# A change to a kernel

A Trainium2 kernel in raw Bass. Each change is traced through the code before it is run; then its result is given, and at the end why.

## The inputs

From the reference program:

~~~python
kernel_name = 'mk_adaln_ffn_d1_seqx_r2_20b41e'
_drawn_inputs = setup_inputs
def setup_inputs(seed: int=0):
    np.random.seed(seed)
    _w = jnp.asarray
    def _rec_inputs():
        import jax
        import jax.numpy as jnp
        _rk = jax.random.key(seed)
        x = -0.000125 + 0.9999 * jax.random.normal(jax.random.fold_in(_rk, 1), (128, 128, 1024), jnp.float32)
        _lenS = 128 - jax.random.randint(jax.random.fold_in(_rk, 7), (128,), 0, max(1, 128 // 4) + 1, jnp.int32)
        _lenS2 = 128 - jax.random.randint(jax.random.fold_in(_rk, 8), (128,), 0, max(1, 128 // 4) + 1, jnp.int32)
        itok_B_0_7 = jax.random.randint(jax.random.fold_in(_rk, 11), (128,), 0, 8, jnp.int32)
        fside_8xS_0 = -0.00162727 + 0.0609077 * jax.random.normal(jax.random.fold_in(_rk, 12), (8, 128), jnp.float32)
        return (x, itok_B_0_7, fside_8xS_0)
    x, itok_B_0_7, fside_8xS_0 = _rec_inputs()
    def _L0_cond_setup():
        import jax, jax.numpy as jnp
        import numpy as np
        B, C, T = (64, 128, 1024)
        D, N = (128, 8)
        key = jax.random.key(seed)
        k_x, k_s, k_w, k_b = jax.random.split(key, 4)
        scale = 1.0 / np.sqrt(C)
        x = jax.random.normal(k_x, (B, C, T), dtype=jnp.float32)
        subjects = jax.random.randint(k_s, (B,), 0, N, dtype=jnp.int64)
        weights = jax.random.normal(k_w, (N, C, D), dtype=jnp.float32) * scale
        bias = jax.random.normal(k_b, (N, D), dtype=jnp.float32) * scale
        return {'x': x, 'subjects': subjects, 'weights': weights, 'bias': bias}
    _L0_cond_all = _L0_cond_setup()
    _L0_cond_in = {k: v for k, v in _L0_cond_all.items() if k in ('weights',)}
    del _L0_cond_all
    def _L0_ffn_setup():
        import jax, jax.numpy as jnp
        import numpy as np
        D_IN = 1024
        D_OUT = 1024
        EPS = 1e-05
        key = jax.random.key(seed)
        k_x, k_w = jax.random.split(key)
        x = jax.random.normal(k_x, (8, 1024, D_IN), dtype=jnp.float32)
        weight = jax.random.normal(k_w, (D_OUT, D_IN), dtype=jnp.float32)
        gamma = jnp.ones((D_OUT,), dtype=jnp.float32)
        beta = jnp.zeros((D_OUT,), dtype=jnp.float32)
        ln_weight = jnp.ones((D_IN,), dtype=jnp.float32)
        ln_bias = jnp.zeros((D_IN,), dtype=jnp.float32)
        return {'x': x, 'weight': weight, 'gamma': gamma, 'beta': beta, 'ln_weight': ln_weight, 'ln_bias': ln_bias}
    _L0_ffn_all = _L0_ffn_setup()
    _L0_ffn_in = {k: v for k, v in _L0_ffn_all.items() if k in ('weight', 'gamma', 'beta', 'ln_weight', 'ln_bias')}
    del _L0_ffn_all
    return {'x': x, 'itok_B_0_7': itok_B_0_7, 'fside_8xS_0': fside_8xS_0, 'L0_cond_weights': _L0_cond_in['weights'], 'L0_ffn_weight': _L0_ffn_in['weight'], 'L0_ffn_gamma': _L0_ffn_in['gamma'], 'L0_ffn_beta': _L0_ffn_in['beta'], 'L0_ffn_ln_weight': _L0_ffn_in['ln_weight'], 'L0_ffn_ln_bias': _L0_ffn_in['ln_bias']}
def setup_inputs(seed=0):
    import zlib
    import numpy as np
    out = dict(_drawn_inputs(seed))
    spreads = {'L0_ffn_gamma': (1.0, 0.2),
     'L0_ffn_beta': (0.0, 0.1),
     'L0_ffn_ln_weight': (1.0, 0.2),
     'L0_ffn_ln_bias': (0.0, 0.1)}
    factors = {}
    for name, (base, spread) in spreads.items():
        noise = np.random.default_rng([zlib.crc32(name.encode()), seed]).standard_normal(out[name].shape)
        drawn = base * np.exp(spread * noise) if base else spread * noise
        out[name] = jnp.asarray(drawn.astype(out[name].dtype))
    for name, factor in factors.items():
        out[name] = (out[name] * factor).astype(out[name].dtype)
    return out
~~~

## The kernel

This version passes the check below.

~~~python
import math
from contextlib import ExitStack
import numpy as np
import concourse.bass as bass
from concourse import mybir
B, C, T = 128, 128, 1024
S = 8
P = 128
K = T // P
HALF = 512
Q = 32
NQ = P // Q
EPS = 1e-5
UNROLL = 4
LATE = 8
def adaln_ffn(nc, x, subject, bias, cond_w, weight, gamma, beta, ln_w, ln_b, out):
    f32, f32r, bf16 = mybir.dt.float32, mybir.dt.float32r, mybir.dt.bfloat16
    ACT, ALU, AX = mybir.ActivationFunctionType, mybir.AluOpType, mybir.AxisListType
    ctx = ExitStack()
    with ctx:
        def sb(name, shape, dt=f32):
            return ctx.enter_context(nc.sbuf_tensor(name, shape, dt))
        def ps(name, shape, dt=f32):
            return ctx.enter_context(nc.psum_tensor(name, shape, dt))
        def sem(name):
            return ctx.enter_context(nc.semaphore(name))
        signT = sb("signT", [P, K, T], f32r)
        subj_w = sb("subj_w", [P, S, C])
        bias_dev = sb("bias_dev", [P, S, C])
        out_gain = sb("out_gain", [P, T])
        out_shift = sb("out_shift", [P, T])
        lnw_t = sb("lnw_t", [P, K])
        lnb_dot = sb("lnb_dot", [P, K])
        subj_id = sb("subj_id", [1, B], mybir.dt.int32)
        neg_half = sb("neg_half", [P, 1])
        ident = sb("ident", [P, P], bf16)
        w_max = sb("w_max", [P, K])
        w_max_row = sb("w_max_row", [P, 1])
        w_max_all = sb("w_max_all", [P, 1])
        w_rows = sb("w_rows", [P, K, T])
        w_sign = sb("w_sign", [P, K, T], bf16)
        xs = sb("xs", [P, UNROLL, T])
        xc = sb("xc", [P, 2, T])
        x_copy = sb("x_copy", [P, T])
        x_sum = sb("x_sum", [P, 2])
        x_mean_neg = sb("x_mean_neg", [P, 2])
        h = sb("h", [P, 2, T])
        hw = sb("hw", [P, 2, T])
        hi = sb("hi", [P, 2, T], f32r)
        lo = sb("lo", [P, 2, T], f32r)
        sq = sb("sq", [P, T])
        rstd = sb("rstd", [P, 2])
        scaled = sb("scaled", [P, T])
        ys = sb("ys", [P, 2, T])
        sq_turn = sb("sq_turn", [P, T // Q])
        sq_group = sb("sq_group", [P, NQ])
        sq_own = sb("sq_own", [P, NQ + 1])
        var_eps = sb("var_eps", [P, 1])
        w_max_rows = sb("w_max_rows", [P, P])
        gamma_col = sb("gamma_col", [P, K])
        beta_col = sb("beta_col", [P, K])
        shift_col = sb("shift_col", [P, K])
        lnb_row = w_rows[:, 0, :]
        lnb_signed = w_rows[:, 1, :]
        w_max_dram = nc.dram_tensor("w_max_dram", (P,), f32).ap()
        shift_dram = nc.dram_tensor("shift_dram", (T,), f32).ap()
        sq_dram = nc.dram_tensor("sq_dram", (NQ, Q, NQ), f32).ap()
        big_ps = ps("big_ps", [P, 2, T])
        h_ps = ps("h_ps", [P, T])
        turn_ps = [big_ps[:, n // 2, (n % 2) * HALF:(n % 2 + 1) * HALF].bitcast(bf16)
                   .rearrange("p (k o) -> p k o", k=K) for n in range(4)]
        x_loaded = [sem(f"x_loaded{n}") for n in range(UNROLL)]
        y_stored = [sem(f"y_stored{n}") for n in range(2)]
        w_loaded = [sem(f"w_loaded{n}") for n in range(K)]
        subj_w_loaded = sem("subj_w_loaded")
        bias_loaded = sem("bias_loaded")
        lnw_loaded = sem("lnw_loaded")
        lnb_loaded = sem("lnb_loaded")
        subj_id_loaded = sem("subj_id_loaded")
        gamma_loaded = sem("gamma_loaded")
        columns_loaded = sem("columns_loaded")
        const_made = sem("const_made")
        eps_made = sem("eps_made")
        signed = sem("signed")
        turned = sem("turned")
        kept = sem("kept")
        w_max_step = sem("w_max_step")
        w_max_put = sem("w_max_put")
        w_max_got = sem("w_max_got")
        w_max_done = sem("w_max_done")
        bias_step = sem("bias_step")
        gain_done = sem("gain_done")
        lnb_step = sem("lnb_step")
        shift_step = sem("shift_step")
        shift_put = sem("shift_put")
        shift_loaded = sem("shift_loaded")
        late_shifted = sem("late_shifted")
        summed = sem("summed")
        mean_done = sem("mean_done")
        centred = sem("centred")
        projected = sem("projected")
        h_done = sem("h_done")
        squared = sem("squared")
        hw_done = sem("hw_done")
        hi_done = sem("hi_done")
        lo_done = sem("lo_done")
        sq_turned = sem("sq_turned")
        sq_grouped = sem("sq_grouped")
        sq_put = sem("sq_put")
        own_free = sem("own_free")
        sq_got = sem("sq_got")
        var_done = sem("var_done")
        rstd_done = sem("rstd_done")
        big_done = sem("big_done")
        big_read = sem("big_read")
        shifted = sem("shifted")
        y_done = sem("y_done")
        last_half_done = sem("last_half_done")
        last_half_scaled = sem("last_half_scaled")
        last_half_y_done = sem("last_half_y_done")
        block = ctx.enter_context(nc.Block())
        @block.sync
        def _(sp):
            def load(b, slot):
                sp.dma_start(xs[:, slot, :], x[bass.ds(b, 1), :, :].rearrange("b c t -> c (b t)"))\
                  .then_inc(x_loaded[slot], 16)
            def store(b, buf):
                sp.wait_ge(y_done, b + 1)
                sp.dma_start(out[bass.ds(b, 1), :, :].rearrange("b c t -> c (b t)"), ys[:, buf, :])\
                  .then_inc(y_stored[buf], 16)
            def regroup_squares(b, first=False):
                sp.wait_ge(sq_grouped, b + 1)
                sp.dma_start(sq_dram.rearrange("g d q -> (g d) q"), sq_group[:]).then_inc(sq_put, 16)
                if not first:
                    sp.wait_ge(var_done, b)
                    sp.sem_inc(own_free, 1)
                sp.wait_ge(sq_put, 16 * (b + 1))
                for q in range(NQ):
                    sp.dma_start(sq_own[q * Q:(q + 1) * Q, 0:NQ], sq_dram[:, :, q].rearrange("g d -> d g"),
                                 allow_slow_non_contiguous=True).then_inc(sq_got, 16)
            def load_weights(j):
                sp.dma_start(w_rows[:, j, :], weight[j * P:(j + 1) * P, :]).then_inc(w_loaded[j], 16)
            load_weights(0)
            load_weights(1)
            load(0, 0)
            sp.dma_start(subj_w[:], cond_w.rearrange("s c d -> c s d")).then_inc(subj_w_loaded, 16)
            sp.dma_start(bias_dev[:], bias.rearrange("s d -> (s d)").partition_broadcast(P)
                         .rearrange("p (s d) -> p s d", s=S)).then_inc(bias_loaded, 16)
            for j in range(2, K):
                load_weights(j)
            load(1, 1)
            sp.dma_start(out_gain[:], gamma.partition_broadcast(P)).then_inc(gamma_loaded, 16)
            load(2, 2)
            load(3, 3)
            sp.wait_ge(w_max_step, 1)
            sp.wait_ge(signed, 1)
            sp.dma_start(lnb_row, ln_b.partition_broadcast(P)).then_inc(lnb_loaded, 16)
            sp.wait_ge(eps_made, 1)
            regroup_squares(0, first=True)
            sp.wait_ge(w_max_step, K + 1)
            sp.dma_start(w_max_dram.rearrange("(p a) -> p a", a=1), w_max_row[:]).then_inc(w_max_put, 16)
            sp.wait_ge(w_max_put, 16)
            sp.dma_start(w_max_rows[:], w_max_dram.partition_broadcast(P)).then_inc(w_max_got, 16)
            regroup_squares(1)
            def turn_around(b, slot):
                store(b, slot % 2)
                load(b + UNROLL, slot)
                regroup_squares(b + 2)
            for b in range(LATE):
                turn_around(b, b % UNROLL)
                if b == 5:
                    sp.wait_ge(shift_step, 2)
                    sp.dma_start(shift_dram.rearrange("(k p) -> p k", p=P), shift_col[:],
                                 allow_slow_non_contiguous=True).then_inc(shift_put, 16)
                if b == 6:
                    sp.wait_ge(shift_put, 16)
                    sp.dma_start(out_shift[:], shift_dram.partition_broadcast(P)).then_inc(shift_loaded, 16)
            with sp.Fori(LATE // UNROLL, B // UNROLL - 1) as g:
                for u in range(UNROLL):
                    turn_around(UNROLL * g + u, u)
            for b in range(B - UNROLL, B - 1):
                store(b, b % 2)
                if b + 2 < B:
                    regroup_squares(b + 2)
            for n, o in enumerate((0, HALF)):
                sp.wait_ge(last_half_y_done, n + 1)
                sp.dma_start(out[B - 1, :, o:o + HALF], ys[:, 1, o:o + HALF]).then_inc(y_stored[1], 16)
            sp.wait_ge(y_stored[0], 16 * (B // 2))
            sp.wait_ge(y_stored[1], 16 * (B // 2 + 1))
        @block.scalar
        def _(act):
            act.dma_start(subj_id[:], subject.rearrange("(a n) -> a n", a=1)).then_inc(subj_id_loaded, 16)
            act.dma_start(lnw_t[:], ln_w.rearrange("(k p) -> p k", p=P), allow_slow_non_contiguous=True)\
               .then_inc(lnw_loaded, 16)
            act.dma_start(gamma_col[:], gamma.rearrange("(k p) -> p k", p=P), allow_slow_non_contiguous=True)\
               .then_inc(columns_loaded, 16)
            act.dma_start(beta_col[:], beta.rearrange("(k p) -> p k", p=P), allow_slow_non_contiguous=True)\
               .then_inc(columns_loaded, 16)
            def centre(b, u, loads, steady):
                par = u % 2
                act.wait_ge(x_loaded[u % UNROLL], 16 * loads)
                nc.scalar.activation(x_copy[:], xs[:, u % UNROLL, :], ACT.Copy,
                                     accum_out=x_sum[:, par:par + 1]).then_inc(summed, 1)
                act.wait_ge(summed, b + 1)
                nc.scalar.activation(x_mean_neg[:, par:par + 1], x_sum[:, par:par + 1], ACT.Copy,
                                     scale=-1.0 / T).then_inc(mean_done, 1)
                act.wait_ge(mean_done, b + 1)
                if steady:
                    act.wait_ge(projected, b - 1)
                nc.scalar.activation(xc[:, par, :], xs[:, u % UNROLL, :], ACT.Identity,
                                     bias=x_mean_neg[:, par:par + 1]).then_inc(centred, 1)
            def high_part(b, par, steady):
                act.wait_ge(hw_done, b + 1)
                if steady:
                    act.wait_ge(big_done, b - 1)
                nc.scalar.activation(hi[:, par, :], hw[:, par, :], ACT.Copy).then_inc(hi_done, 1)
            def square(b, par, first=False):
                if not first:
                    act.wait_ge(sq_turned, b)
                nc.scalar.activation(sq[:], h[:, par, :], ACT.Square, scale=1.0 / math.sqrt(T))\
                  .then_inc(squared, 1)
            def scale_and_square(b, par, steady):
                act.wait_ge(h_done, b + 1)
                if steady:
                    act.wait_ge(lo_done, b - 1)
                for k in range(K):
                    last = nc.scalar.activation(hw[:, par, k * P:(k + 1) * P],
                                                h[:, par, k * P:(k + 1) * P],
                                                ACT.Copy, scale=lnw_t[:, k:k + 1])
                last.then_inc(hw_done, 1)
                high_part(b, par, steady)
                square(b, par)
            def sign(j):
                act.wait_ge(w_loaded[j], 16)
                nc.scalar.activation(w_sign[:, j, :], w_rows[:, j, :], ACT.Sign).then_inc(signed, 1)
            sign(0)
            sign(1)
            centre(0, 0, 1, False)
            for j in range(2, 7):
                sign(j)
            high_part(0, 0, False)
            sign(7)
            centre(1, 1, 1, False)
            square(0, 0, first=True)
            def window(i, u, loads, steady):
                centre(i + 2, u + 2, loads + (u + 2) // UNROLL, steady or i + 2 >= 2)
                scale_and_square(i + 1, (u + 1) % 2, steady or i + 1 >= 2)
            for i in range(UNROLL):
                window(i, i, 1, False)
            with act.Fori(1, B // UNROLL - 1) as g:
                for u in range(UNROLL):
                    window(UNROLL * g + u, u, g + 1, True)
            for u in range(UNROLL):
                i = B - UNROLL + u
                if i + 2 < B:
                    centre(i + 2, u + 2, B // UNROLL, True)
                if i + 1 < B:
                    scale_and_square(i + 1, (u + 1) % 2, True)
        @block.tensor
        def _(pe):
            def project(b, par, first=False):
                s = pe.value_load(subj_id[0:1, bass.ds(b, 1)], min_val=0, max_val=S - 1)
                pe.wait_ge(centred, b + 1)
                if not first:
                    pe.wait_ge(h_done, b)
                for k in range(K):
                    last = nc.tensor.matmul(h_ps[:, k * P:(k + 1) * P], xc[:, par, k * P:(k + 1) * P],
                                            subj_w[:, bass.ds(s, 1), :].rearrange("c a d -> c (a d)"),
                                            start=True, stop=True)
                last.then_inc(projected, 1)
            def large_product(b, par, steady):
                pe.wait_ge(hi_done, b + 1)
                pe.wait_ge(lo_done, b + 1)
                if steady:
                    pe.wait_ge(big_read, b - 1)
                for k in range(K):
                    for part in (hi, lo):
                        for o in (0, HALF):
                            last = product_step(par, k, part, o)
                last.then_inc(big_done, 1)
            def first_large_product():
                pe.wait_ge(hi_done, 1)
                pe.wait_ge(lo_done, 1)
                for o in (0, HALF):
                    pe.wait_ge(kept, 5 if o == 0 else K)
                    for k in range(K):
                        for part in (hi, lo):
                            last = product_step(0, k, part, o)
                        if o == 0 and k == 3:
                            project(1, 1)
                last.then_inc(big_done, 1)
            def product_step(par, k, part, o):
                return nc.tensor.matmul(big_ps[:, par, o:o + HALF], part[:, par, k * P:(k + 1) * P],
                                        signT[:, k, o:o + HALF], start=(k == 0 and part is hi),
                                        stop=(k == K - 1 and part is lo))
            def last_large_product(b, par):
                pe.wait_ge(hi_done, b + 1)
                pe.wait_ge(lo_done, b + 1)
                pe.wait_ge(big_read, b - 1)
                for o in (0, HALF):
                    for k in range(K):
                        for part in (hi, lo):
                            last = product_step(par, k, part, o)
                    last.then_inc(last_half_done, 1)
            pe.wait_ge(const_made, 3)
            def turn(j):
                pe.wait_ge(signed, j + 1)
                if j >= 4:
                    pe.wait_ge(kept, j - 3)
                for k in range(K):
                    last = nc.tensor.transpose(turn_ps[j % 4][:, k, :], w_sign[:, j, k * P:(k + 1) * P],
                                               ident[:])
                last.then_inc(turned, 1)
            turn(0)
            turn(1)
            pe.wait_ge(subj_id_loaded, 16)
            pe.wait_ge(subj_w_loaded, 16)
            project(0, 0, first=True)
            for j in range(2, K):
                turn(j)
            first_large_product()
            def window(i, u, steady):
                project(i + 1, (u + 1) % 2)
                large_product(i, u % 2, steady)
            for i in range(1, UNROLL):
                window(i, i, i >= 2)
            with pe.Fori(1, B // UNROLL - 1) as g:
                for u in range(UNROLL):
                    window(UNROLL * g + u, u, True)
            for u in range(UNROLL):
                i = B - UNROLL + u
                if i + 1 < B:
                    project(i + 1, (u + 1) % 2)
                if i + 1 < B:
                    large_product(i, u % 2, True)
                else:
                    last_large_product(i, u % 2)
        @block.vector
        def _(dve):
            def scale_product(b, u):
                par = u % 2
                dve.wait_ge(big_done, b + 1)
                dve.wait_ge(rstd_done, b + 1)
                nc.vector.scalar_tensor_tensor(scaled[:], big_ps[:, par, :], rstd[:, par:par + 1],
                                               out_gain[:], ALU.mult, ALU.mult).then_inc(big_read, 1)
            def add_x(b, u, stores, late):
                dve.wait_ge(big_read, b + 1)
                if late:
                    dve.wait_ge(shifted, b - (LATE - 1))
                if stores is not None:
                    dve.wait_ge(y_stored[u % 2], 16 * stores)
                nc.vector.tensor_tensor(ys[:, u % 2, :], scaled[:], xs[:, u % UNROLL, :], ALU.add)\
                  .then_inc(y_done, 1)
            def take_h(b, u, steady):
                par = u % 2
                s = dve.value_load(subj_id[0:1, bass.ds(b, 1)], min_val=0, max_val=S - 1)
                dve.wait_ge(projected, b + 1)
                if steady:
                    dve.wait_ge(squared, b - 1)
                    dve.wait_ge(hw_done, b - 1)
                nc.vector.tensor_tensor(h[:, par, :].rearrange("p (k d) -> p k d", k=K),
                                        h_ps[:].rearrange("p (k d) -> p k d", k=K),
                                        bias_dev[:, bass.ds(s, 1), :].broadcast_to([P, K, C]),
                                        ALU.add).then_inc(h_done, 1)
            def shift_x(b, u):
                dve.wait_ge(centred, b + 1)
                nc.vector.tensor_tensor(xs[:, u % UNROLL, :], xs[:, u % UNROLL, :], out_shift[:],
                                        ALU.add).then_inc(shifted, 1)
            def low_part(b, par, steady):
                dve.wait_ge(hi_done, b + 1)
                if steady:
                    dve.wait_ge(big_done, b - 1)
                else:
                    dve.wait_ge(lo_done, b)
                nc.vector.tensor_tensor(lo[:, par, :], hw[:, par, :], hi[:, par, :].bitcast(f32),
                                        ALU.subtract).then_inc(lo_done, 1)
            def sum_partitions(b, first=False):
                dve.wait_ge(squared, b + 1)
                nc.vector.tensor_reduce(sq_turn[:], sq[:].rearrange("p (n d) -> p n d", d=Q),
                                        AX.X, ALU.add, apply_transpose=True).then_inc(sq_turned, 1)
                dve.wait_ge(sq_turned, b + 1)
                if not first:
                    dve.wait_ge(sq_put, 16 * b)
                nc.vector.tensor_reduce(sq_group[:], sq_turn[:].rearrange("p (k q) -> p q k", k=K),
                                        AX.X, ALU.add).then_inc(sq_grouped, 1)
            def variance(b, first=False):
                dve.wait_ge(sq_got, 16 * NQ * (b + 1))
                if not first:
                    dve.wait_ge(rstd_done, b)
                nc.vector.tensor_reduce(var_eps[:], sq_own[:], AX.X, ALU.add).then_inc(var_done, 1)
            def keep(j):
                dve.wait_ge(turned, j + 1)
                nc.vector.tensor_copy(signT[:, :, j * P:(j + 1) * P], turn_ps[j % 4])\
                  .then_inc(kept, 1)
            def block_max(j):
                dve.wait_ge(w_loaded[j], 16)
                nc.vector.tensor_reduce(w_max[:, j:j + 1], w_rows[:, j, :], AX.X, ALU.max,
                                        apply_absolute_value=True).then_inc(w_max_step, 1)
            block_max(0)
            keep(0)
            block_max(1)
            keep(1)
            dve.wait_ge(bias_loaded, 16)
            nc.vector.tensor_scalar(h[:, 1, :], bias_dev[:].rearrange("p s d -> p (s d)"), float(T),
                                    1.0 / T, ALU.mult, ALU.mult).then_inc(bias_step, 1)
            dve.wait_ge(bias_step, 1)
            nc.vector.tensor_tensor(bias_dev[:].rearrange("p s d -> p (s d)"),
                                    bias_dev[:].rearrange("p s d -> p (s d)"), h[:, 1, :],
                                    ALU.subtract).then_inc(bias_step, 1)
            dve.wait_ge(bias_step, 2)
            dve.wait_ge(subj_id_loaded, 16)
            block_max(2)
            take_h(0, 0, False)
            for j in range(2, K):
                keep(j)
            block_max(3)
            sum_partitions(0, first=True)
            block_max(4)
            take_h(1, 1, False)
            block_max(5)
            block_max(6)
            block_max(7)
            dve.wait_ge(w_max_step, K)
            nc.vector.tensor_reduce(w_max_row[:], w_max[:], AX.X, ALU.max).then_inc(w_max_step, 1)
            low_part(1, 1, False)
            sum_partitions(1)
            variance(0, first=True)
            def make_gain():
                dve.wait_ge(w_max_got, 16)
                nc.vector.tensor_reduce(w_max_all[:], w_max_rows[:], AX.X, ALU.max).then_inc(w_max_done, 1)
                dve.wait_ge(gamma_loaded, 16)
                dve.wait_ge(w_max_done, 1)
                nc.vector.tensor_scalar(out_gain[:], out_gain[:], w_max_all[:, 0:1], None, ALU.mult)\
                  .then_inc(gain_done, 1)
                dve.wait_ge(gain_done, 1)
            def dot_with_lnb(j):
                dve.wait_ge(signed, K)
                dve.wait_ge(lnb_loaded, 16)
                if j:
                    dve.wait_ge(lnb_step, j)
                nc.vector.scalar_tensor_tensor(lnb_signed, w_sign[:, j, :], 1.0, lnb_row,
                                               ALU.mult, ALU.mult, accum_out=lnb_dot[:, j:j + 1])\
                  .then_inc(lnb_step, 1)
            def make_shift():
                dve.wait_ge(columns_loaded, 32)
                dve.wait_ge(lnb_step, K)
                nc.vector.scalar_tensor_tensor(shift_col[:], lnb_dot[:], w_max_all[:, 0:1], gamma_col[:],
                                               ALU.mult, ALU.mult).then_inc(shift_step, 1)
                dve.wait_ge(shift_step, 1)
                nc.vector.tensor_tensor(shift_col[:], shift_col[:], beta_col[:], ALU.add)\
                  .then_inc(shift_step, 1)
            def finish(b, u, stores, late):
                if late:
                    shift_x(b, u)
                add_x(b, u, stores, late)
            take_h(2, 2, True)
            make_gain()
            scale_product(0, 0)
            finish(0, 0, None, False)
            variance(1)
            low_part(2, 0, True)
            sum_partitions(2)
            def window(i, u, stores, late):
                scale_product(i - 1, u - 1)
                take_h(i + 1, u + 1, True)
                finish(i - 1, u - 1, stores, late)
                variance(i)
                low_part(i + 1, (u + 1) % 2, True)
                sum_partitions(i + 1)
            for i in range(2, LATE + 1):
                window(i, i, (i - 1) // 2 if i >= 3 else None, False)
                if i <= 5:
                    dot_with_lnb(2 * i - 4)
                    dot_with_lnb(2 * i - 3)
                if i == 5:
                    make_shift()
            dve.wait_ge(shift_loaded, 16)
            with dve.Fori(LATE // UNROLL, B // UNROLL - 1) as g:
                for u in range(1, UNROLL + 1):
                    window(UNROLL * g + u, u, (UNROLL // 2) * g + (u - 1) // 2, True)
            for i in range(B - UNROLL + 1, B):
                scale_product(i - 1, i - 1)
                if i + 1 < B:
                    take_h(i + 1, i + 1, True)
                finish(i - 1, i - 1, (i - 1) // 2, True)
                variance(i)
                if i + 1 < B:
                    low_part(i + 1, (i + 1) % 2, True)
                    sum_partitions(i + 1)
            shift_x(B - 1, B - 1)
            dve.wait_ge(rstd_done, B)
            dve.wait_ge(shifted, B - LATE)
            dve.wait_ge(y_stored[1], 16 * (B // 2 - 1))
            for n, o in enumerate((0, HALF)):
                cols = slice(o, o + HALF)
                dve.wait_ge(last_half_done, n + 1)
                nc.vector.scalar_tensor_tensor(scaled[:, cols], big_ps[:, 1, cols], rstd[:, 1:2],
                                               out_gain[:, cols], ALU.mult, ALU.mult)\
                  .then_inc(last_half_scaled, 1)
                dve.wait_ge(last_half_scaled, n + 1)
                nc.vector.tensor_tensor(ys[:, 1, cols], scaled[:, cols], xs[:, UNROLL - 1, cols],
                                        ALU.add).then_inc(last_half_y_done, 1)
        @block.gpsimd
        def _(pool):
            nc.gpsimd.memset(neg_half[:], -0.5).then_inc(const_made, 1)
            nc.gpsimd.memset(ident[:], 0.0).then_inc(const_made, 1)
            pool.wait_ge(const_made, 2)
            nc.gpsimd.affine_select(out=ident[:], in_=ident[:], compare_op=ALU.not_equal, fill=1.0,
                                    base=0, pattern=[[-1, P]], channel_multiplier=1)\
              .then_inc(const_made, 1)
            nc.gpsimd.memset(sq_own[:, NQ:], EPS).then_inc(eps_made, 1)
            pool.wait_ge(lnw_loaded, 16)
            pool.wait_ge(h_done, 1)
            nc.gpsimd.tensor_tensor(hw[:, 0, :].rearrange("p (k d) -> p k d", k=K),
                                    h[:, 0, :].rearrange("p (k d) -> p k d", k=K),
                                    lnw_t[:].rearrange("p (k a) -> p k a", a=1).broadcast_to([P, K, P]),
                                    ALU.mult).then_inc(hw_done, 1)
            pool.wait_ge(hi_done, 1)
            pool.wait_ge(hw_done, 1)
            nc.gpsimd.tensor_tensor(lo[:, 0, :], hw[:, 0, :], hi[:, 0, :].bitcast(f32), ALU.subtract)\
              .then_inc(lo_done, 1)
            def inverse_deviation(b, par, steady):
                pool.wait_ge(var_done, b + 1)
                if steady:
                    pool.wait_ge(big_read, b - 1)
                nc.gpsimd.tensor_tensor(rstd[:, par:par + 1], var_eps[:], neg_half[:],
                                        ALU.pow).then_inc(rstd_done, 1)
            def shift_late(b):
                pool.wait_ge(shift_loaded, 16)
                pool.wait_ge(y_stored[b % 2], 16 * (b // 2 + 1))
                pool.dma_start(out[b, :, :], out_shift[:], accum_op=ALU.add).then_inc(late_shifted, 16)
            for b in range(2 * LATE + 4):
                inverse_deviation(b, b % 2, b >= 2)
                if LATE + 3 <= b < 2 * LATE + 3:
                    shift_late(b - (LATE + 3))
            with pool.Fori(LATE + 2, B // 2) as g:
                for par in range(2):
                    inverse_deviation(2 * g + par, par, True)
            pool.wait_ge(late_shifted, 16 * LATE)
_INS = ["x", "itok_B_0_7", "fside_8xS_0", "L0_cond_weights", "L0_ffn_weight", "L0_ffn_gamma",
        "L0_ffn_beta", "L0_ffn_ln_weight", "L0_ffn_ln_bias"]
def kernel(**inputs):
    import concourse.bacc as bacc
    from concourse.bass_utils import run_bass_kernel_spmd
    nc = bacc.Bacc("TRN2", target_bir_lowering=False, num_devices=1)
    arrays, aps = {}, []
    for name in _INS:
        a = np.ascontiguousarray(inputs[name])
        arrays[f"in_{name}"] = a
        aps.append(nc.dram_tensor(f"in_{name}", a.shape, mybir.dt.from_np(a.dtype),
                                  kind="ExternalInput").ap())
    aps.append(nc.dram_tensor("out_0", (B, C, T), mybir.dt.float32, kind="ExternalOutput").ap())
    adaln_ffn(nc, *aps)
    result = run_bass_kernel_spmd(nc, [arrays], core_ids=[0])
    return result.results[0]["out_0"]
~~~

## The check

Each version is built for the chip and then run in the instruction-level simulator with its race detector on. The run must end, and the outputs must be finite and agree with the reference within bounds. A version can fail by a data race, a semaphore race, a deadlock, NaN or inf, wrong values, a read of memory that it has not written, or a refusal by the build. The simulator fills memory that was never written with NaN and refuses most reads of bytes that still belong to an earlier tile.

## Change 1, to the kernel above

~~~diff
--- before.py
+++ after.py
@@ -30,7 +30,7 @@
         out_gain = sb("out_gain", [P, T])
         out_shift = sb("out_shift", [P, T])
         lnw_t = sb("lnw_t", [P, K])
-        lnb_dot = sb("lnb_dot", [P, K])
+        w_max_pairs = sb("w_max_pairs", [P, K // 2])
         subj_id = sb("subj_id", [1, B], mybir.dt.int32)
         neg_half = sb("neg_half", [P, 1])
         ident = sb("ident", [P, P], bf16)
@@ -56,14 +56,16 @@
         sq_group = sb("sq_group", [P, NQ])
         sq_own = sb("sq_own", [P, NQ + 1])
         var_eps = sb("var_eps", [P, 1])
-        w_max_rows = sb("w_max_rows", [P, P])
-        gamma_col = sb("gamma_col", [P, K])
-        beta_col = sb("beta_col", [P, K])
-        shift_col = sb("shift_col", [P, K])
+        lnb_dot = sb("lnb_dot", [P, Q])
+        lnb_turn = sb("lnb_turn", [P, Q])
         lnb_row = w_rows[:, 0, :]
         lnb_signed = w_rows[:, 1, :]
-        w_max_dram = nc.dram_tensor("w_max_dram", (P,), f32).ap()
-        shift_dram = nc.dram_tensor("shift_dram", (T,), f32).ap()
+        beta_row = w_rows[:, 2, :]
+        w_max_rows = w_rows[:, 3, 0:P * K // 2]
+        bias_row = ys[0:1, 0, :]
+        one_row = ys[0:1, 1, 0:P]
+        w_max_dram = nc.dram_tensor("w_max_dram", (P * K // 2,), f32).ap()
+        lnb_dram = nc.dram_tensor("lnb_dram", (K, NQ, Q), f32).ap()
         sq_dram = nc.dram_tensor("sq_dram", (NQ, Q, NQ), f32).ap()
         big_ps = ps("big_ps", [P, 2, T])
         h_ps = ps("h_ps", [P, T])
@@ -78,7 +80,9 @@
         lnb_loaded = sem("lnb_loaded")
         subj_id_loaded = sem("subj_id_loaded")
         gamma_loaded = sem("gamma_loaded")
-        columns_loaded = sem("columns_loaded")
+        beta_loaded = sem("beta_loaded")
+        one_made = sem("one_made")
+        bias_spread = sem("bias_spread")
         const_made = sem("const_made")
         eps_made = sem("eps_made")
         signed = sem("signed")
@@ -90,10 +94,11 @@
         w_max_done = sem("w_max_done")
         bias_step = sem("bias_step")
         gain_done = sem("gain_done")
+        lnb_cleared = sem("lnb_cleared")
         lnb_step = sem("lnb_step")
         shift_step = sem("shift_step")
-        shift_put = sem("shift_put")
-        shift_loaded = sem("shift_loaded")
+        lnb_put = sem("lnb_put")
+        lnb_got = sem("lnb_got")
         late_shifted = sem("late_shifted")
         summed = sem("summed")
         mean_done = sem("mean_done")
@@ -144,8 +149,6 @@
             load_weights(1)
             load(0, 0)
             sp.dma_start(subj_w[:], cond_w.rearrange("s c d -> c s d")).then_inc(subj_w_loaded, 16)
-            sp.dma_start(bias_dev[:], bias.rearrange("s d -> (s d)").partition_broadcast(P)
-                         .rearrange("p (s d) -> p s d", s=S)).then_inc(bias_loaded, 16)
             for j in range(2, K):
                 load_weights(j)
             load(1, 1)
@@ -155,12 +158,16 @@
             sp.wait_ge(w_max_step, 1)
             sp.wait_ge(signed, 1)
             sp.dma_start(lnb_row, ln_b.partition_broadcast(P)).then_inc(lnb_loaded, 16)
+            sp.wait_ge(w_max_step, 3)
+            sp.wait_ge(signed, 3)
+            sp.dma_start(beta_row, beta.partition_broadcast(P)).then_inc(beta_loaded, 16)
             sp.wait_ge(eps_made, 1)
             regroup_squares(0, first=True)
             sp.wait_ge(w_max_step, K + 1)
-            sp.dma_start(w_max_dram.rearrange("(p a) -> p a", a=1), w_max_row[:]).then_inc(w_max_put, 16)
+            sp.dma_start(w_max_dram.rearrange("(p a) -> p a", p=P), w_max_pairs[:]).then_inc(w_max_put, 16)
             sp.wait_ge(w_max_put, 16)
-            sp.dma_start(w_max_rows[:], w_max_dram.partition_broadcast(P)).then_inc(w_max_got, 16)
+            sp.wait_ge(signed, 4)
+            sp.dma_start(w_max_rows, w_max_dram.partition_broadcast(P)).then_inc(w_max_got, 16)
             regroup_squares(1)
             def turn_around(b, slot):
                 store(b, slot % 2)
@@ -168,13 +175,12 @@
                 regroup_squares(b + 2)
             for b in range(LATE):
                 turn_around(b, b % UNROLL)
-                if b == 5:
-                    sp.wait_ge(shift_step, 2)
-                    sp.dma_start(shift_dram.rearrange("(k p) -> p k", p=P), shift_col[:],
-                                 allow_slow_non_contiguous=True).then_inc(shift_put, 16)
-                if b == 6:
-                    sp.wait_ge(shift_put, 16)
-                    sp.dma_start(out_shift[:], shift_dram.partition_broadcast(P)).then_inc(shift_loaded, 16)
+                if b == 4:
+                    sp.wait_ge(lnb_step, K + 1)
+                    for q in range(NQ):
+                        sp.dma_start(lnb_dram[:, q, :], lnb_turn[q * Q:q * Q + K, :]).then_inc(lnb_put, 16)
+                    sp.wait_ge(lnb_put, 16 * NQ)
+                    sp.dma_start(out_shift[:], lnb_dram.rearrange("k q d -> (k q d)").partition_broadcast(P))                      .then_inc(lnb_got, 16)
             with sp.Fori(LATE // UNROLL, B // UNROLL - 1) as g:
                 for u in range(UNROLL):
                     turn_around(UNROLL * g + u, u)
@@ -189,13 +195,10 @@
             sp.wait_ge(y_stored[1], 16 * (B // 2 + 1))
         @block.scalar
         def _(act):
+            act.dma_start(bias_row, bias.rearrange("(a s) d -> a (s d)", a=1)).then_inc(bias_loaded, 16)
             act.dma_start(subj_id[:], subject.rearrange("(a n) -> a n", a=1)).then_inc(subj_id_loaded, 16)
             act.dma_start(lnw_t[:], ln_w.rearrange("(k p) -> p k", p=P), allow_slow_non_contiguous=True)\
                .then_inc(lnw_loaded, 16)
-            act.dma_start(gamma_col[:], gamma.rearrange("(k p) -> p k", p=P), allow_slow_non_contiguous=True)\
-               .then_inc(columns_loaded, 16)
-            act.dma_start(beta_col[:], beta.rearrange("(k p) -> p k", p=P), allow_slow_non_contiguous=True)\
-               .then_inc(columns_loaded, 16)
             def centre(b, u, loads, steady):
                 par = u % 2
                 act.wait_ge(x_loaded[u % UNROLL], 16 * loads)
@@ -311,8 +314,15 @@
                     last = nc.tensor.transpose(turn_ps[j % 4][:, k, :], w_sign[:, j, k * P:(k + 1) * P],
                                                ident[:])
                 last.then_inc(turned, 1)
+            pe.wait_ge(one_made, 1)
+            pe.wait_ge(bias_loaded, 16)
+            for o in (0, HALF):
+                last = nc.tensor.matmul(h_ps[:, o:o + HALF], one_row, bias_row[:, o:o + HALF],
+                                        start=True, stop=True)
+            last.then_inc(bias_spread, 1)
             turn(0)
             turn(1)
+            pe.wait_ge(bias_step, 2)
             pe.wait_ge(subj_id_loaded, 16)
             pe.wait_ge(subj_w_loaded, 16)
             project(0, 0, first=True)
@@ -396,23 +406,23 @@
                 dve.wait_ge(w_loaded[j], 16)
                 nc.vector.tensor_reduce(w_max[:, j:j + 1], w_rows[:, j, :], AX.X, ALU.max,
                                         apply_absolute_value=True).then_inc(w_max_step, 1)
+            nc.vector.memset(one_row, 1.0).then_inc(one_made, 1)
+            nc.vector.memset(lnb_dot[:], 0.0).then_inc(lnb_cleared, 1)
             block_max(0)
-            keep(0)
-            block_max(1)
-            keep(1)
-            dve.wait_ge(bias_loaded, 16)
-            nc.vector.tensor_scalar(h[:, 1, :], bias_dev[:].rearrange("p s d -> p (s d)"), float(T),
-                                    1.0 / T, ALU.mult, ALU.mult).then_inc(bias_step, 1)
+            dve.wait_ge(bias_spread, 1)
+            nc.vector.tensor_scalar(h[:, 1, :], h_ps[:], float(T), 1.0 / T, ALU.mult, ALU.mult)              .then_inc(bias_step, 1)
             dve.wait_ge(bias_step, 1)
-            nc.vector.tensor_tensor(bias_dev[:].rearrange("p s d -> p (s d)"),
-                                    bias_dev[:].rearrange("p s d -> p (s d)"), h[:, 1, :],
+            nc.vector.tensor_tensor(bias_dev[:].rearrange("p s d -> p (s d)"), h_ps[:], h[:, 1, :],
                                     ALU.subtract).then_inc(bias_step, 1)
             dve.wait_ge(bias_step, 2)
+            keep(0)
+            keep(1)
+            block_max(1)
             dve.wait_ge(subj_id_loaded, 16)
-            block_max(2)
             take_h(0, 0, False)
             for j in range(2, K):
                 keep(j)
+            block_max(2)
             block_max(3)
             sum_partitions(0, first=True)
             block_max(4)
@@ -421,13 +431,14 @@
             block_max(6)
             block_max(7)
             dve.wait_ge(w_max_step, K)
-            nc.vector.tensor_reduce(w_max_row[:], w_max[:], AX.X, ALU.max).then_inc(w_max_step, 1)
+            nc.vector.tensor_reduce(w_max_pairs[:], w_max[:].rearrange("p (a b) -> p a b", b=2),
+                                    AX.X, ALU.max).then_inc(w_max_step, 1)
             low_part(1, 1, False)
             sum_partitions(1)
             variance(0, first=True)
             def make_gain():
                 dve.wait_ge(w_max_got, 16)
-                nc.vector.tensor_reduce(w_max_all[:], w_max_rows[:], AX.X, ALU.max).then_inc(w_max_done, 1)
+                nc.vector.tensor_reduce(w_max_all[:], w_max_rows, AX.X, ALU.max).then_inc(w_max_done, 1)
                 dve.wait_ge(gamma_loaded, 16)
                 dve.wait_ge(w_max_done, 1)
                 nc.vector.tensor_scalar(out_gain[:], out_gain[:], w_max_all[:, 0:1], None, ALU.mult)\
@@ -436,58 +447,60 @@
             def dot_with_lnb(j):
                 dve.wait_ge(signed, K)
                 dve.wait_ge(lnb_loaded, 16)
+                dve.wait_ge(lnb_cleared, 1)
                 if j:
                     dve.wait_ge(lnb_step, j)
                 nc.vector.scalar_tensor_tensor(lnb_signed, w_sign[:, j, :], 1.0, lnb_row,
                                                ALU.mult, ALU.mult, accum_out=lnb_dot[:, j:j + 1])\
                   .then_inc(lnb_step, 1)
+            def turn_dots():
+                dve.wait_ge(lnb_step, K)
+                nc.vector.transpose(lnb_turn[:], lnb_dot[:]).then_inc(lnb_step, 1)
             def make_shift():
-                dve.wait_ge(columns_loaded, 32)
-                dve.wait_ge(lnb_step, K)
-                nc.vector.scalar_tensor_tensor(shift_col[:], lnb_dot[:], w_max_all[:, 0:1], gamma_col[:],
-                                               ALU.mult, ALU.mult).then_inc(shift_step, 1)
+                dve.wait_ge(lnb_got, 16)
+                nc.vector.tensor_tensor(out_shift[:], out_shift[:], out_gain[:], ALU.mult)                  .then_inc(shift_step, 1)
                 dve.wait_ge(shift_step, 1)
-                nc.vector.tensor_tensor(shift_col[:], shift_col[:], beta_col[:], ALU.add)\
-                  .then_inc(shift_step, 1)
-            def finish(b, u, stores, late):
-                if late:
-                    shift_x(b, u)
-                add_x(b, u, stores, late)
+                dve.wait_ge(beta_loaded, 16)
+                nc.vector.tensor_tensor(out_shift[:], out_shift[:], beta_row, ALU.add)                  .then_inc(shift_step, 1)
+                dve.wait_ge(shift_step, 2)
             take_h(2, 2, True)
             make_gain()
             scale_product(0, 0)
-            finish(0, 0, None, False)
+            add_x(0, 0, None, False)
             variance(1)
             low_part(2, 0, True)
             sum_partitions(2)
-            def window(i, u, stores, late):
+            def window(i, u, stores, late, shift):
                 scale_product(i - 1, u - 1)
                 take_h(i + 1, u + 1, True)
-                finish(i - 1, u - 1, stores, late)
+                add_x(i - 1, u - 1, stores, late)
                 variance(i)
+                if shift:
+                    shift_x(i + 1, u + 1)
                 low_part(i + 1, (u + 1) % 2, True)
                 sum_partitions(i + 1)
             for i in range(2, LATE + 1):
-                window(i, i, (i - 1) // 2 if i >= 3 else None, False)
+                if i == LATE - 1:
+                    make_shift()
+                window(i, i, (i - 1) // 2 if i >= 3 else None, False, i + 1 >= LATE)
                 if i <= 5:
                     dot_with_lnb(2 * i - 4)
                     dot_with_lnb(2 * i - 3)
                 if i == 5:
-                    make_shift()
-            dve.wait_ge(shift_loaded, 16)
+                    turn_dots()
             with dve.Fori(LATE // UNROLL, B // UNROLL - 1) as g:
                 for u in range(1, UNROLL + 1):
-                    window(UNROLL * g + u, u, (UNROLL // 2) * g + (u - 1) // 2, True)
+                    window(UNROLL * g + u, u, (UNROLL // 2) * g + (u - 1) // 2, True, True)
             for i in range(B - UNROLL + 1, B):
                 scale_product(i - 1, i - 1)
                 if i + 1 < B:
                     take_h(i + 1, i + 1, True)
-                finish(i - 1, i - 1, (i - 1) // 2, True)
+                add_x(i - 1, i - 1, (i - 1) // 2, True)
                 variance(i)
                 if i + 1 < B:
+                    shift_x(i + 1, i + 1)
                     low_part(i + 1, (i + 1) % 2, True)
                     sum_partitions(i + 1)
-            shift_x(B - 1, B - 1)
             dve.wait_ge(rstd_done, B)
             dve.wait_ge(shifted, B - LATE)
             dve.wait_ge(y_stored[1], 16 * (B // 2 - 1))
@@ -526,7 +539,7 @@
                 nc.gpsimd.tensor_tensor(rstd[:, par:par + 1], var_eps[:], neg_half[:],
                                         ALU.pow).then_inc(rstd_done, 1)
             def shift_late(b):
-                pool.wait_ge(shift_loaded, 16)
+                pool.wait_ge(shift_step, 2)
                 pool.wait_ge(y_stored[b % 2], 16 * (b // 2 + 1))
                 pool.dma_start(out[b, :, :], out_shift[:], accum_op=ALU.add).then_inc(late_shifted, 16)
             for b in range(2 * LATE + 4):
~~~

### Trace

1. Hunks in order.
- Buffers: `lnb_dot` grows to [P,32]. `w_max_pairs` [P,4] and `lnb_turn` [P,32] appear, and the column buffers go.
- Aliases: `beta_row` = `w_rows[:,2,:]`, `w_max_rows` = `w_rows[:,3,0:512]`, `bias_row` and `one_row` in partition 0 of `ys`.
- DRAM: `w_max_dram` holds 512 floats; `lnb_dram` is (8,4,32).
- SP: bias load removed, beta load added, w_max trip widened, lnb trip at b == 4.
- ACT: loads `bias_row`; column loads removed.
- PE: two ones-matmuls into `h_ps`, and a `bias_step` wait before `project(0)`.
- DVE: two memsets, bias from `h_ps`, keeps and maxima reordered, `turn_dots`, row-form `make_shift`, and `shift_x` one window ahead.
- Pool: waits `shift_step` 2.

2. Are the ones-matmuls legal and fed? lhsT `one_row` is [1,128], rhs is [1,512], both fp32 at partition 0. Each output is 512 fp32, one bank, with `start=True`. DVE's memset gives `one_made` 1; the ACT DMA gives `bias_loaded` 16; PE waits for both. The increment sits on the second matmul, and the Trainium skill's TensorE page states that matmuls complete in program order, so `bias_spread` 1 covers both banks.

3. Who else touches `ys` and `h_ps`? `add_x(0)` first overwrites `ys[:,0]`, after DVE's `bias_spread` wait, so PE's reads are finished. `ys[:,1]` is first overwritten by `add_x(1)`, later still. `h_ps` is read twice by DVE, ending in `bias_step` 2, and `project(0)` follows PE's wait for 2. `turn(0)` and `turn(1)` write `big_ps`, in other banks. The subtraction has one PSUM tensor and one SBUF tensor, which is legal. `h[:,1,:]` is rewritten by `take_h(1)` only after DVE waited for 2.

4. Can the startup lock? DVE: memsets, `block_max(0)` (`w_loaded[0]`), `bias_spread`. PE reaches that after `const_made` 3, which Pool gives alone. Then PE turns 0 and 1 need `signed` 2 from ACT, needing only weight loads. `project(0)` needs `bias_step` 2 (given before `keep(0)`), `subj_w_loaded` and `centred` 1. Turns 4..7 need `kept` 1..4; DVE keeps 0 and 1, then `take_h(0)`, then 2..7, each with its turn reachable. No cycle appears.

5. SP's new wait `w_max_step` 3: `block_max(2)` comes after `keep(7)` and needs nothing from SP beyond loads already issued. `regroup_squares(0)` follows; DVE's `variance(0)` comes much later. `signed` 3 means `sign(2)` has read row block 2. The beta DMA therefore overwrites finished data.

6. Is `w_max_rows` over live data? It needs `block_max(3)` finished, covered by `w_max_step` 9, and `sign(3)` finished, covered by `signed` 4. Pairwise max of [P,4,2] on X gives [P,4]; stored as 512 contiguous floats and broadcast to [128,512], its max is the max over all 1024 rows, as formerly. `w_max_put` 16 separates the DRAM write and read. `lnb_signed` uses block 1 and `lnb_row` block 0, so the four aliases are disjoint.

7. Layout of the dots. `lnb_dot[p,j]` is the dot for weight row 128j+p. The Trainium skill's VectorE page says the DVE transpose works on separate 32×32 blocks; hence `lnb_turn[32q+j,d] = lnb_dot[32q+d,j]`. The DMA for q moves rows 32q..32q+7 to `lnb_dram[:,q,:]`, giving flat index 128j+32q+d, exactly the row number. Columns 8..31 are zeroed by the memset, with `lnb_cleared` waited before the first accumulator write. The transpose waits for `lnb_step` 8 and makes 9.

8. Does b == 4 on SP lock against DVE? `turn_around(4)` needs `y_done` 5 and `sq_grouped` 7, both from window 5. It also waits `var_done` 6, from `variance(5)` in that same window. `turn_dots` follows window 5 directly. Window 6 needs `variance(6)`, whose regroup was in `turn_around(4)`. `make_shift` before window 7 waits `lnb_got`, issued by SP with no need of window 6. The four puts share one semaphore, but the wait is for 64, their full sum.

9. Values of the shift: `out_shift * out_gain + beta_row` = dot·w_max·gamma + beta; `out_gain` is final after `gain_done` 1. Each DVE read-after-write here has a wait (`shift_step` 1, then 2). Pool's late additions wait for 2 as well, so they see the finished row.

10. Is `shift_x` too early or miscounted? Window 7 shifts image 8 in slot 0. Its load was issued in `turn_around(4)`, before the lnb wait. `shift_x(8)` waits `centred` 9, after ACT's two reads of that slot. Window 8 shifts image 9, increment 2. First loop trip (i=9): `add_x(8)` needs `shifted` 1, present; it shifts image 10, u+1=2, slot 2. A middle trip with g=15, u=4 has i=64: `add_x(63)` needs 56, `shift_x(65)` uses slot 1. The last trip is g=30, u=4, i=124, shifting 125. The tail shifts 126 and 127. The total is 128−8=120, the final wait. Images 0..7 stay unshifted in `xs` and receive the Pool DMA addition once each.

11. Can a slot be reloaded under a shift? `load(b+4)` follows `y_done` b+1, and `add_x(b)` runs after a completed `shift_x(b)`: is its wait strong enough? `shifted` ≥ b−7 is exactly the count after shift b, since counts begin at image 8. Slots of neighbouring images differ, so the earlier shift does not meet `add_x(b)`.

12. Weighing: no fault was found. The riskiest new access is the shift of `xs` one window ahead, closed by `dve.wait_ge(centred, b + 1)` and `dve.wait_ge(shifted, b - (LATE - 1))`. Next is the reuse of `w_rows`, closed by the `w_max_step` and `signed` waits. Residual doubt lies in the builder's acceptance of the fp32 [128,32] transpose, on which the Trainium skill gives no dtype rule. The forecast is a pass.

Verdict before the run: it passes the check (chance of passing: 88 in 100).

### Result

The version passed the check. It also gave the right result on a Trainium2 chip.

## Why change 1 passed

A near version read memory that it had not written, or went out of bounds:

~~~text
RuntimeError: Attempt to read data for sbuf tensor lnb_dot (id: 38) accessed memory that's partially uninitialized
~~~

From that version to this one:

~~~diff
--- before.py
+++ after.py
@@ -95,4 +95,5 @@
         bias_step = sem("bias_step")
         gain_done = sem("gain_done")
+        lnb_cleared = sem("lnb_cleared")
         lnb_step = sem("lnb_step")
         shift_step = sem("shift_step")
@@ -407,4 +408,5 @@
                                         apply_absolute_value=True).then_inc(w_max_step, 1)
             nc.vector.memset(one_row, 1.0).then_inc(one_made, 1)
+            nc.vector.memset(lnb_dot[:], 0.0).then_inc(lnb_cleared, 1)
             block_max(0)
             dve.wait_ge(bias_spread, 1)
@@ -446,4 +448,5 @@
                 dve.wait_ge(signed, K)
                 dve.wait_ge(lnb_loaded, 16)
+                dve.wait_ge(lnb_cleared, 1)
                 if j:
                     dve.wait_ge(lnb_step, j)
~~~

`nc.vector.transpose(lnb_turn[:], lnb_dot[:])` reads all 32 columns of `lnb_dot`, while the eight `dot_with_lnb` calls write only columns 0 to 7 through `accum_out=lnb_dot[:, j:j + 1]`. In this version `nc.vector.memset(lnb_dot[:], 0.0)` writes columns 8 to 31 first. `dve.wait_ge(lnb_cleared, 1)` puts the memset before the first accumulator write, so it cannot erase a dot.

The near version lacks the memset, its semaphore and that wait. It stops with "partially uninitialized" on `lnb_dot`. The message does not name the reader, but the transpose is the only printed instruction that reads this tensor. The rule, from the stated check and the message, is that every byte a VectorE operand reads must have been written, even if its result is unused.

By the 32×32 block rule of the Trainium skill's VectorE page, column c of block q lands in row 32q+c of `lnb_turn`. SP stores only `lnb_turn[q * Q:q * Q + K, :]`, eight rows per block, so columns 8 to 31 never reach `lnb_dram`. By that reading, stale bytes there would not change the output on a chip; the near version on a chip is not run.

The trace in hindsight. Step 7 decided it: it noted that the memset zeroes columns 8 to 31, and that `lnb_cleared` orders the memset before the accumulators. One detail of step 8 is false: `turn_dots` does not follow window 5 directly, since `dot_with_lnb(6)` and `dot_with_lnb(7)` run between them. Neither waits for anything that SP issues after its wait for `lnb_step` 9, so the conclusion of that step stands. Step 12 ranked the early shift of `xs` as the riskiest access; the near run shows that the unwritten columns were a real trap, which step 7 had already closed. The recount agrees: `lnb_step` reaches 9, `lnb_put` 64, and `shifted` 120. The doubt left in step 12, whether the fp32 [128, 32] transpose is accepted, is settled by the build and simulator pass, and separately by the right result on the chip. That pass also agrees with the index map of step 7.

To carry over. When a small tensor is widened to fill a 32×32 block transpose, check that every column the transpose reads has been written, and that the clearing write is ordered before the partial writes.
